# A change to a kernel

A Trainium2 kernel in Tile. Each change is traced through the code before it is run; then its result is given, and at the end why.

## The inputs

From the reference program:

~~~python
kernel_name = 'mk_conv_preact_d4_conv_nchw384_098fb3'
~~~

The reference program's inputs, by name, type and shape:

~~~text
x: float32 [8, 384, 32, 32]
L0_conv_in_proj_w: float32 [1536, 384]
L0_conv_conv_w: float32 [768, 3]
L0_conv_conv_b: float32 [768]
L0_conv_x_proj_w: float32 [56, 768]
L0_conv_dt_proj_w: float32 [768, 24]
L0_conv_dt_proj_b: float32 [768]
L0_conv_A_log: float32 [768, 16]
L0_conv_D: float32 [768]
L0_conv_out_proj_w: float32 [384, 768]
L1_conv_fft_filter: float32 [384, 8, 5]
L1_conv_w_in: float32 [384, 384]
L1_conv_w_dw: float32 [384, 1, 3, 3]
L1_conv_w_out: float32 [384, 192]
L2_conv_ln_w: float32 [384]
L2_conv_ln_b: float32 [384]
L2_conv_in_proj_w: float32 [1536, 384]
L2_conv_conv_w: float32 [768, 3]
L2_conv_conv_b: float32 [768]
L2_conv_x_proj_w: float32 [56, 768]
L2_conv_dt_proj_w: float32 [768, 24]
L2_conv_dt_proj_b: float32 [768]
L2_conv_A_log: float32 [768, 16]
L2_conv_D: float32 [768]
L2_conv_out_proj_w: float32 [384, 768]
L2_conv_mlp_w1: float32 [1536, 384]
L2_conv_mlp_b1: float32 [1536]
L2_conv_mlp_w2: float32 [384, 1536]
L2_conv_mlp_b2: float32 [384]
L3_conv_k: float32 [384, 1, 3, 3]
~~~

## The kernel

This version passes the check below. Parts that the changes do not touch are left out, as marked.

~~~python
from collections import deque
from contextlib import ExitStack
import numpy as np
import concourse.bass as bass
import concourse.tile as tile
from concourse import mybir
from concourse._compat import with_exitstack
F32 = mybir.dt.float32
AF = mybir.ActivationFunctionType
ALU = mybir.AluOpType
PSUM = bass.MemoryType.PSUM
DRAM = bass.MemoryType.DRAM
P = 128
B, C, H, W = 8, 384, 32, 32
L = H * W
KC = C // P
DI = 2 * C
ND = DI // P
NS = 16
R = C // 16
DT0 = 2 * NS
RX = DT0 + 1 + R
T = 512
NCH = L // T
FF = 4 * C
NF = FF // P
Q96 = C // 4
PS = 8
GS = C // 32
GN_EPS = 1e-5
LN_EPS = 1e-5
E8 = 8
NSUB = 4
# ... lines 34 to 43 stand in the diff
def _img(ap):
# ... lines 45 to 60 stand in the diff
        live["ps"] += 1
# ... lines 62 to 67 stand in the diff
            if act_set["now"] != "exp":
                nc.scalar.preload_act_table_set(SET_EXP)
                act_set["now"] = "exp"
# ... lines 71 to 76 stand in the diff
    nc.sync.dma_start(selbc, a["c_selbc"])
    sely = const.tile([P, NSUB, 32], F32, name="sely")
    nc.sync.dma_start(sely, a["c_sely"])
    selr = const.tile([P, NSUB, P], F32, name="selr")
    nc.sync.dma_start(selr, a["c_selr"])
    one_row = const.tile([RX, 1], F32, name="one_row")
    nc.sync.dma_start(one_row, a["c_one"])
    eps_gn = const.tile([P, 1], F32, name="eps_gn")
    nc.vector.memset(eps_gn, GN_EPS)
    eps_ln = const.tile([P, 1], F32, name="eps_ln")
    nc.vector.memset(eps_ln, LN_EPS)
# ... lines 88 to 115 stand in the diff
        act(nmean, ps, AF.Copy, scale=-1.0)
        ps_done()
        yield
        dv = wk.tile([P, KC, 1], F32, tag="gdv", name="gdv", bufs=2)
# ... lines 120 to 131 stand in the diff
        return rstd, nbias
    def group_norm(dst, src, k, stats):
        rstd, nbias = stats
# ... lines 135 to 141 stand in the diff
        w["in"] = wk.tile([P, KC, 2 * DI], F32, tag="w_in", name="w_in")
        for k in range(KC):
            nc.sync.dma_start(w["in"][:, k, :], a[pre + "in_proj"][k * P : (k + 1) * P, :])
        w["x"] = wk.tile([P, ND, RX], F32, tag="w_x", name="w_x")
# ... lines 146 to 165 stand in the diff
            return x
        def load_block(b, h, k):
# ... lines 168 to 216 stand in the diff
                nc.gpsimd.tensor_mul(
                    hal[:, :, 0:2], prev, vec[:, :, 0:1].to_broadcast([P, ND, 2])
# ... lines 219 to 273 stand in the diff
                .unsqueeze(0).to_broadcast([NS, E8, 2 * T]),
            )
        def times(s, i, j, engine, in_=None):
            g = s["g", i]
            engine.tensor_mul(
                g, g if in_ is None else in_,
# ... lines 280 to 286 stand in the diff
                nc.tensor.matmul(
                    dA[:, j, :], selr[rows, sub, :], s["dt"][k][rows, :], start=True, stop=True
                )
            if i % PER_K == PER_K - 1:
# ... lines 291 to 298 stand in the diff
                nc.vector.tensor_tensor_scan(
                    h[:, j, :],
                    dA[:, j, :],
                    g[:, j, :],
                    0.0 if s["c"] == 0 else carry[:, q : q + 1],
# ... lines 304 to 440 stand in the diff
        w1out = p1.tile([Q96, 2, C], F32, name="w1out")
        w1dw = p1.tile([Q96, 4, 9], F32, name="w1dw")
        dft = p1.tile([P, P], F32, name="dft")
        idft = p1.tile([P, P], F32, name="idft")
        gain = p1.tile([P, C], F32, name="gain")
        tp = p1.tile([Q96, 4, H + 2, W + 2], F32, name="tp")
        def load_layer1():
            nc.sync.dma_start(w1in, a["l1_w_in"].rearrange("(k p) o -> p k o", p=P))
            nc.sync.dma_start(w1out, a["l1_w_out"].rearrange("(k p) o -> p k o", p=Q96))
            nc.sync.dma_start(w1dw, a["l1_w_dw"].rearrange("(k p) t -> p k t", p=Q96))
            nc.sync.dma_start(dft, a["c_dft"])
            nc.sync.dma_start(idft, a["c_idft"])
            filt = p1.tile([40, C], F32, tag="tpix", name="filt", bufs=2)
            spread = p1.tile([40, P], F32, tag="spec", name="spread", bufs=2)
            nc.sync.dma_start(filt, a["l1_filter"])
            nc.sync.dma_start(spread, a["c_spread"])
            ps = yield from ps_tile("ps_gain")
            nc.tensor.matmul(ps[:, :C], spread, filt, start=True, stop=True)
            nc.vector.tensor_copy(gain, ps[:, :C])
            ps_done()
# ... lines 461 to 467 stand in the diff
            for hb in range(H // PS):
                xl = p1.tile([P, KC, 2, P], F32, tag="xl", name="xl")
                for k in range(KC):
                    group_norm(
                        xl[:, k].rearrange("p g (h w) -> p h g w", w=2 * PS),
                        x[:, k, hb * 256 : (hb + 1) * 256].rearrange(
                            "p (h g w) -> p h g w", g=2, w=2 * PS
                        ),
                        k,
# ... lines 477 to 522 stand in the diff
                        win = tp[:, j, 16 * hf + t // 3 : 16 * hf + t // 3 + 16,
# ... lines 524 to 559 stand in the diff
        ln_w, ln_b, b1, b2 = (
            vec2[:, 0:3], vec2[:, 3:6], vec2[:, 6 : 6 + NF], vec2[:, 18:21],
# ... lines 562 to 641 stand in the diff
            for k in range(KC):
                for hf in range(2):
                    rows = slice(hf * 512, (hf + 1) * 512)
# ... lines 645 to 653 stand in the diff
                            dw3[:, k, t : t + 1],
                            _img(ps),
# ... lines 656 to 667 stand in the diff
    y, x = np.meshgrid(np.arange(PS), np.arange(PS), indexing="ij")
    rows, spread = [], []
    for l in range(PS // 2 + 1):
        for k in range(PS):
            phase = 2 * np.pi * (k * y + l * x) / PS
            own = l in (0, PS // 2)
            if own and k in (0, PS // 2):
                basis = [np.cos(phase) / PS]
            elif own and k > PS // 2:
                continue
            else:
# ... lines 679 to 690 left out
    spread = np.concatenate([np.stack(spread)] * 2)
    selbc = np.zeros((DT0, 2, NS, E8))
# ... lines 693 to 714 left out
def _blocks(v, p=P):
    v = v.reshape(-1, p, v.shape[1] if v.ndim > 1 else 1)
    return np.ascontiguousarray(v.transpose(1, 0, 2))
def kernel(**inputs):
    import concourse.bacc as bacc
    from concourse.bass_utils import run_bass_kernel_spmd
    g = {k: np.asarray(v) for k, v in inputs.items()}
    def t(v):
        return np.ascontiguousarray(v.T)
    arrays = {"x": np.ascontiguousarray(g["x"].reshape(B, C, L))}
    for n, pre in (("l0_", "L0_conv_"), ("l2_", "L2_conv_")):
        for m in ("in_proj", "out_proj"):
            arrays[n + m] = t(g[f"{pre}{m}_w"])
        xw = g[f"{pre}x_proj_w"]
        arrays[n + "x_proj"] = t(np.concatenate([xw[R:], np.zeros((1, DI), xw.dtype), xw[:R]]))
        arrays[n + "dt_proj"] = np.concatenate(
# ... lines 731 to 738 stand in the diff
    arrays["l1_w_in"] = t(g["L1_conv_w_in"])
    arrays["l1_w_out"] = t(g["L1_conv_w_out"])
    arrays["l1_w_dw"] = np.ascontiguousarray(g["L1_conv_w_dw"].reshape(C, 9))
    arrays["l1_filter"] = t(g["L1_conv_fft_filter"].reshape(C, 40))
    arrays["l2_mlp_w1"] = np.ascontiguousarray(
        g["L2_conv_mlp_w1"].reshape(NF, P, KC, P).transpose(0, 3, 2, 1)
    )
    arrays["l2_mlp_w2"] = np.ascontiguousarray(
        g["L2_conv_mlp_w2"].reshape(KC, P, NF, P).transpose(0, 3, 2, 1)
    )
    arrays["l23_vec"] = np.concatenate(
# ... lines 750 to 759 left out
        axis=1,
# ... lines 761 to 772 left out
~~~

## The check

Each version is built for the chip and then run in the instruction-level simulator with its race detector on. The run must end, and the outputs must be finite and agree with the reference within bounds. A version can fail by a data race, a semaphore race, a deadlock, NaN or inf, wrong values, a read of memory that it has not written, or a refusal by the build. The simulator fills memory that was never written with NaN and refuses most reads of bytes that still belong to an earlier tile. Tile gives a tile its slot at its first write; tiles of one tag take their slots in the order in which the code first writes them, while other ready work may be reordered; a deadlock over slots is found when the kernel is built.

## Change 1, to the kernel above

~~~diff
--- before.py
+++ after.py
@@ -34,10 +34,12 @@
 PAIRS = [(k, s, jp) for k in range(ND) for s in range(NSUB) for jp in range(2)]
 NPAIR = len(PAIRS)
 PER_K = NPAIR // ND
+NH = ND // 2
 AHEAD = 4
-END_RATE = 2
-NDT = 8
-NBANK = 2
+NG = 8
+NDT = 7
+NBANK = 3
+PE_STEP, DVE_STEP = 2.8, 0.9
 SET_EXP = "natural_log_exp_and_others"
 def _flat(ap):
     return ap.rearrange("p a b -> p (a b)")
@@ -45,16 +47,39 @@
     return ap.rearrange("p (h w) -> p h w", w=W)
 def _pool_pair(i):
     return i % 2 == 1
+class Lane:
+    def __init__(self, steps):
+        self.of = deque()
+        self.done, self.steps = 0, steps
+    def add(self, gen):
+        self.of.append(gen)
+    def step(self):
+        while self.of:
+            if next(self.of[0], self) is not self:
+                self.done += 1
+                return
+            self.of.popleft()
 @with_exitstack
 def tile_conv_preact_d4(ctx: ExitStack, tc: tile.TileContext, a: dict, out: bass.AP):
     nc = tc.nc
+    ctx.enter_context(tc.manual_schedule())
     const = ctx.enter_context(tc.tile_pool(name="const", bufs=1))
     dram = ctx.enter_context(tc.tile_pool(name="dram", bufs=1, space=DRAM))
     wk = ctx.enter_context(tc.tile_pool(name="wk", bufs=1))
     psg = ctx.enter_context(tc.tile_pool(name="psg", bufs=NBANK, space=PSUM))
-    psa = ctx.enter_context(tc.tile_pool(name="psa", bufs=2, space=PSUM))
-    psy = ctx.enter_context(tc.tile_pool(name="psy", bufs=2, space=PSUM))
+    psa = ctx.enter_context(tc.tile_pool(name="psa", bufs=1, space=PSUM))
+    psy = ctx.enter_context(tc.tile_pool(name="psy", bufs=1, space=PSUM))
     live = {"ps": 0, "dt": 0}
+    cost = {"pe": 0.0, "dve": 0.0}
+    def mm(out_, lhsT, rhs, start=True, stop=True):
+        cost["pe"] += 0.86 * rhs.free_size() / 512
+        nc.tensor.matmul(out_, lhsT, rhs, start=start, stop=stop)
+    def stt(out_, in0, scalar, in1, op0, op1):
+        cost["dve"] += 0.2 + 1.05e-3 * in0.free_size()
+        nc.vector.scalar_tensor_tensor(out_, in0, scalar, in1, op0, op1)
+    def dve(op, out_, *args):
+        cost["dve"] += 0.15 + 1.05e-3 * args[0].free_size()
+        getattr(nc.vector, op)(out_, *args)
     def ps_tile(name):
         while live["ps"] >= NBANK:
             yield
@@ -62,6 +87,28 @@
         return psg.tile([P, 512], F32, tag="ps", name=name)
     def ps_done():
         live["ps"] -= 1
+    def pipe(units, deep=2):
+        flying = []
+        units = deque(units)
+        while units or flying:
+            for f in list(flying):
+                if f["stages"]:
+                    f["stages"].popleft()(f["ps"])
+                if f["bank"] and (not f["stages"] or f["stages"][0] is None):
+                    f["bank"] = False
+                    ps_done()
+                    if f["stages"]:
+                        f["stages"].popleft()
+                if not f["stages"]:
+                    flying.remove(f)
+            if units and live["ps"] < NBANK and sum(f["bank"] for f in flying) < deep:
+                name, stages = units.popleft()
+                live["ps"] += 1
+                ps = psg.tile([P, 512], F32, tag="ps", name=name)
+                stages[0](ps)
+                flying.append({"stages": deque(stages[1:]), "ps": ps, "bank": True})
+            if units or flying:
+                yield
     act_set = {"now": None}
     def act(out_, in_, func, **kw):
         if func in (AF.Exp, AF.Ln):
@@ -71,6 +118,9 @@
         elif func not in (AF.Identity, AF.Copy, AF.Square, AF.Abs):
             act_set["now"] = func
         nc.scalar.activation(out_, in_, func, **kw)
+    def rsqrt(out_, in_, eps):
+        act(out_, in_, AF.Ln, bias=eps)
+        act(out_, out_, AF.Exp, scale=-0.5)
     gmat = const.tile([P, KC, C], F32, name="gmat")
     nc.sync.dma_start(gmat, a["c_group"].rearrange("(k p) c -> p k c", p=P))
     selbc = const.tile([DT0, 2, P], F32, name="selbc")
@@ -88,28 +138,33 @@
     ln_mean = const.tile([P, P], F32, name="ln_mean")
     nc.vector.memset(ln_mean, 1.0 / C)
     carry = const.tile([P, 2 * NPAIR], F32, name="carry")
+    dAs = psa.tile([P, 2, 2, T], F32, name="dA")
     x_mid = dram.tile([B, C, L], F32, name="x_mid")
     def group_stats(block):
         st = wk.tile([P, KC, 2, 6], F32, tag="st", name="st", bufs=2)
         mv = wk.tile([P, KC, 2], F32, tag="mv", name="mv", bufs=2)
         for h in range(2):
             for k in range(KC):
+                cost["dve"] += 0.7
                 nc.vector.bn_stats(st[:, k, h, :], block(h, k))
                 yield
         for k in range(KC):
             nc.vector.bn_aggr(mv[:, k, :], _flat(st[:, k]))
+        yield
         def group_mean(v):
             ps = yield from ps_tile("ps_gn")
             for m in range(KC):
                 ks = [k for k in range(KC) if abs(k - m) <= 1]
                 for k in ks:
-                    nc.tensor.matmul(
+                    mm(
                         ps[:, m : m + 1],
                         gmat[:, k, m * P : (m + 1) * P],
                         v[:, k, :],
                         start=k == ks[0],
                         stop=k == ks[-1],
                     )
+            cost["pe"] += 1.2
+            yield
             return ps[:, 0:KC].unsqueeze(2)
         ps = yield from group_mean(mv[:, :, 0:1])
         nmean = wk.tile([P, KC, 1], F32, tag="gnm", name="gnm", bufs=2)
@@ -120,12 +175,12 @@
         nc.gpsimd.tensor_add(dv, mv[:, :, 0:1], nmean)
         nc.gpsimd.tensor_mul(dv, dv, dv)
         nc.gpsimd.tensor_add(dv, dv, mv[:, :, 1:2])
+        yield
         ps = yield from group_mean(dv)
+        rstd = wk.tile([P, KC, 1], F32, tag="grstd", name="grstd", bufs=3)
+        rsqrt(rstd, ps, eps_gn)
+        ps_done()
         yield
-        rstd = wk.tile([P, KC, 1], F32, tag="grstd", name="grstd", bufs=3)
-        act(rstd, ps, AF.Sqrt, bias=eps_gn)
-        ps_done()
-        nc.vector.reciprocal(rstd, rstd)
         nbias = wk.tile([P, KC, 1], F32, tag="gnb", name="gnb", bufs=3)
         nc.gpsimd.tensor_mul(nbias, nmean, rstd)
         yield
@@ -135,7 +190,7 @@
         act(dst, src, AF.Identity, scale=rstd[:, k, :], bias=nbias[:, k, :])
     def load_mamba(pre):
         w = {}
-        w["vec"] = wk.tile([P, ND, 5], F32, tag="w_vec", name="w_vec")
+        w["vec"] = wk.tile([P, ND, 4], F32, tag="w_vec", name="w_vec")
         nc.sync.dma_start(w["vec"], a[pre + "vec"])
         w["A"] = wk.tile([P, 2 * NPAIR], F32, tag="w_A", name="w_A")
         nc.sync.dma_start(w["A"], a[pre + "A"])
@@ -146,20 +201,21 @@
         nc.sync.dma_start(w["x"], a[pre + "x_proj"].rearrange("(d p) r -> p d r", p=P))
         w["dt"] = wk.tile([RX, DI], F32, tag="w_dt", name="w_dt")
         nc.sync.dma_start(w["dt"][DT0:RX, :], a[pre + "dt_proj"])
+        w["D"] = wk.tile([P, ND, P], F32, tag="w_D", name="w_D")
+        nc.sync.dma_start(w["D"], a[pre + "D"].rearrange("d p q -> p d q"))
         w["out"] = wk.tile([P, ND, C], F32, tag="w_out", name="w_out")
         nc.sync.dma_start(w["out"], a[pre + "out_proj"].rearrange("(d p) c -> p d c", p=P))
         act(w["A"], w["A"], AF.Exp)
         nc.vector.tensor_scalar_mul(w["A"], w["A"], -1.0)
         return w
-    def mamba_phase(pre, src, normalise, after_out, tail, load_more, after_chunk=None):
+    def mamba_phase(pre, src, normalise, after_out, tail, load_more, n_end, after_chunk=None):
         w = load_mamba(pre)
         vec = w["vec"]
         A = w["A"]
         stats = {}
         xt_of = {}
-        xf_next = {}
         def load_half(b, h):
-            x = wk.tile([P, KC, T], F32, tag="xf", name="xf", bufs=2)
+            x = wk.tile([P, KC, T], F32, tag="xf", name="xf")
             nc.sync.dma_start(
                 x, src[b, :, h * T : (h + 1) * T].rearrange("(k p) l -> p k l", p=P)
             )
@@ -168,49 +224,71 @@
             x = wk.tile([P, T], F32, tag="spm", name="xk", bufs=2)
             nc.sync.dma_start(x, src[b, k * P : (k + 1) * P, h * T : (h + 1) * T])
             return x
+        def project(s, d, at):
+            def run(ps):
+                for k in range(KC):
+                    mm(
+                        ps,
+                        w["in"][:, k, at + d * P : at + (d + 1) * P],
+                        s["xn"][:, k, :],
+                        start=k == 0,
+                        stop=k == KC - 1,
+                    )
+            return run
+        def gates(s):
+            z = s["z"] = [
+                wk.tile([P, NH, T], F32, tag="z", name="z", bufs=2) for _ in range(2)
+            ]
+            def evict(d):
+                return lambda ps: act(z[d // NH][:, d % NH, :], ps, AF.Copy)
+            yield from pipe(
+                ("ps_z", [project(s, d, DI), evict(d)]) for d in range(ND)
+            )
+            for h in range(2):
+                act(_flat(z[h]), _flat(z[h]), AF.Silu)
+            yield
         def front(s):
             b, c = s["b"], s["c"]
+            s["xn"] = load_half(b, c)
             if c == 0:
-                s["xn"] = load_half(b, 0)
+                kept = [load_block(b, 1, k) for k in range(2)]
+                yield
                 stats[b] = yield from group_stats(
-                    lambda h, k: s["xn"][:, k, :] if h == 0 else load_block(b, 1, k)
+                    lambda h, k: s["xn"][:, k, :] if h == 1
+                    else kept[k] if k < 2 else load_block(b, 1, k)
                 )
             else:
-                s["xn"] = load_half(b, c)
+                yield
+                yield
             xn = s["xn"]
             for k in range(KC):
                 group_norm(xn[:, k, :], xn[:, k, :], k, stats[b])
             yield
             if normalise:
                 yield from normalise(xn)
-            u = s["u"] = wk.tile([P, ND, T], F32, tag="u", name="u", bufs=2)
-            xt = xt_of[c] = wk.tile([P, ND, 2], F32, tag="xt", name="xt", bufs=2)
-            for d in range(ND):
-                ps = yield from ps_tile("ps_in")
-                for k in range(KC):
-                    nc.tensor.matmul(
-                        ps,
-                        w["in"][:, k, d * P : (d + 1) * P],
-                        xn[:, k, :],
-                        start=k == 0,
-                        stop=k == KC - 1,
-                    )
-                act(
-                    u[:, d, :], ps, AF.Identity, scale=vec[:, d, 2:3], bias=vec[:, d, 3:4]
-                )
-                if c < NCH - 1:
-                    act(xt[:, d, :], ps[:, T - 2 : T], AF.Copy)
-                for j in (1, 2):
-                    nc.vector.scalar_tensor_tensor(
-                        u[:, d, j:T],
-                        ps[:, 0 : T - j],
-                        vec[:, d, 2 - j : 3 - j],
-                        u[:, d, j:T],
-                        ALU.mult,
-                        ALU.add,
-                    )
-                ps_done()
-                yield
+            uh = s["u"] = [
+                wk.tile([P, NH, T], F32, tag="u", name="u", bufs=4) for _ in range(2)
+            ]
+            u = [uh[d // NH][:, d % NH, :] for d in range(ND)]
+            if c < NCH - 1:
+                xt = xt_of[c] = wk.tile([P, ND, 2], F32, tag="xt", name="xt")
+            def tap(d):
+                def run(ps):
+                    act(u[d], ps, AF.Identity, scale=vec[:, d, 2:3], bias=vec[:, d, 3:4])
+                    if c < NCH - 1:
+                        act(xt[:, d, :], ps[:, T - 2 : T], AF.Copy)
+                return run
+            def taps(d):
+                def run(ps):
+                    for j in (1, 2):
+                        stt(
+                            u[d][:, j:T], ps[:, 0 : T - j], vec[:, d, 2 - j : 3 - j],
+                            u[d][:, j:T], ALU.mult, ALU.add,
+                        )
+                return run
+            yield from pipe(
+                ("ps_in", [project(s, d, 0), tap(d), taps(d)]) for d in range(ND)
+            )
             if c > 0:
                 prev = xt_of[c - 1]
                 hal = wk.tile([P, ND, 3], F32, tag="hal", name="hal")
@@ -219,55 +297,81 @@
                 )
                 nc.gpsimd.tensor_mul(hal[:, :, 2:3], prev[:, :, 1:2], vec[:, :, 1:2])
                 nc.gpsimd.tensor_add(hal[:, :, 0:1], hal[:, :, 0:1], hal[:, :, 2:3])
-                nc.gpsimd.tensor_add(u[:, :, 0:2], u[:, :, 0:2], hal[:, :, 0:2])
-                yield
-            act(_flat(u), _flat(u), AF.Silu)
+                for h in range(2):
+                    nc.gpsimd.tensor_add(
+                        uh[h][:, :, 0:2], uh[h][:, :, 0:2],
+                        hal[:, h * NH : (h + 1) * NH, 0:2],
+                    )
+                yield
+            for h in range(2):
+                act(_flat(uh[h]), _flat(uh[h]), AF.Silu)
             yield
             ps = yield from ps_tile("ps_x")
             for d in range(ND):
-                nc.tensor.matmul(
-                    ps[:RX, :], w["x"][:, d, :], u[:, d, :], start=d == 0, stop=d == ND - 1
-                )
+                mm(ps[:RX, :], w["x"][:, d, :], u[d], start=d == 0, stop=d == ND - 1)
+                if d == NH - 1:
+                    yield
+            yield
             dbc = wk.tile([RX, T], F32, tag="dbc", name="dbc")
             act(dbc, ps[:RX, :], AF.Identity, bias=one_row)
             ps_done()
             yield
-            s["bc"] = wk.tile([P, 2, T], F32, tag="bc", name="bc", bufs=2)
-            for j in range(2):
-                ps = yield from ps_tile("ps_bc")
-                nc.tensor.matmul(ps, selbc[:, j, :], dbc[0:DT0, :], start=True, stop=True)
-                act(s["bc"][:, j, :], ps, AF.Copy)
-                ps_done()
-            yield
-            s["dt"], s["dud"] = [], []
-            for d in range(ND):
-                while live["dt"] >= NDT:
+            bc = s["bc"] = wk.tile([P, 2, T], F32, tag="bc", name="bc", bufs=2)
+            s["dt"], s["dud"] = [None] * ND, [None] * ND
+            def spread(j):
+                return [
+                    lambda ps: mm(ps, selbc[:, j, :], dbc[0:DT0, :]),
+                    lambda ps: act(bc[:, j, :], ps, AF.Copy),
+                ]
+            def step_dt(d):
+                m, dt, du = {}, {}, {}
+                def product(ps):
+                    mm(ps, w["dt"][DT0:RX, d * P : (d + 1) * P], dbc[DT0:RX, :])
+                def log(ps):
+                    v = m[0] = wk.tile([P, T], F32, tag="spm", name="spm", bufs=2)
+                    act(v, ps, AF.Abs)
+                    act(v, v, AF.Exp, scale=-1.0)
+                    act(v, v, AF.Ln, bias=1.0)
+                def plus(ps):
+                    v = s["dt"][d] = wk.tile([P, T], F32, tag="dt", name="dt", bufs=NDT)
+                    stt(v, ps, 0.0, m[0], ALU.max, ALU.add)
+                def times_u(ps):
+                    v = du[0] = wk.tile([P, T], F32, tag="du", name="du", bufs=2)
+                    nc.gpsimd.tensor_mul(v, s["dt"][d], u[d])
+                def spill(ps):
+                    to = dram.tile(
+                        [2, NSUB * E8, 2, T], F32, tag="dud", name="dud", bufs=2 * ND
+                    )
+                    s["dud"][d] = to
+                    for j in range(4):
+                        nc.sync.dma_start(
+                            to[j // 2, :, j % 2, :], du[0][32 * j : 32 * (j + 1), :]
+                        )
+                return [product, log, plus, None, times_u, spill]
+            yield from pipe([("ps_bc", spread(j)) for j in range(2)])
+            yield
+            def when_free():
+                for d in range(ND):
+                    while live["dt"] >= NDT:
+                        yield None
+                    live["dt"] += 1
+                    yield ("ps_dt", step_dt(d))
+            todo = when_free()
+            flying = []
+            for unit in todo:
+                if unit is not None:
+                    flying.append(pipe([unit]))
+                while True:
+                    flying = [f for f in flying if next(f, f) is not f]
                     yield
-                live["dt"] += 1
-                ps = yield from ps_tile("ps_dt")
-                nc.tensor.matmul(
-                    ps, w["dt"][DT0:RX, d * P : (d + 1) * P], dbc[DT0:RX, :],
-                    start=True, stop=True,
-                )
-                m = wk.tile([P, T], F32, tag="spm", name="spm", bufs=2)
-                act(m, ps, AF.Abs)
-                act(m, m, AF.Exp, scale=-1.0)
-                act(m, m, AF.Ln, bias=1.0)
-                yield
-                dt = wk.tile([P, T], F32, tag="dt", name="dt", bufs=NDT)
-                s["dt"].append(dt)
-                nc.vector.scalar_tensor_tensor(dt, ps, 0.0, m, ALU.max, ALU.add)
-                ps_done()
-                du = wk.tile([P, T], F32, tag="du", name="du", bufs=2)
-                nc.gpsimd.tensor_mul(du, dt, u[:, d, :])
-                to = dram.tile([2, NSUB * E8, 2, T], F32, tag="dud", name="dud", bufs=2 * ND)
-                s["dud"].append(to)
-                for j in range(4):
-                    nc.sync.dma_start(to[j // 2, :, j % 2, :], du[32 * j : 32 * (j + 1), :])
+                    if len(flying) < 3:
+                        break
+            while flying:
+                flying = [f for f in flying if next(f, f) is not f]
                 yield
         def begin(s, i):
             k, sub, jp = PAIRS[i]
-            t = s["g", i] = wk.tile([P, 2, T], F32, tag="g", name="g", bufs=7)
+            t = s["g", i] = wk.tile([P, 2, T], F32, tag="g", name="g", bufs=NG)
             nc.sync.dma_start(
                 _flat(t),
                 s["dud"][k][jp, E8 * sub : E8 * (sub + 1)].rearrange("e j t -> e (j t)")
@@ -280,7 +384,7 @@
                 s["bc"][:, j, :].unsqueeze(1).to_broadcast([P, 2, T]),
             )
         def decay(s, i):
-            dA = s["dA", i] = psa.tile([P, 2, T], F32, tag="dA", name="dA")
+            dA = dAs[:, i % 2]
             k, sub, jp = PAIRS[i]
             for j in range(2):
                 rows = slice(32 * (2 * jp + j), 32 * (2 * jp + j + 1))
@@ -291,8 +395,12 @@
                 live["dt"] -= 1
             for j in range(2):
                 act(dA[:, j, :], dA[:, j, :], AF.Exp, scale=A[:, 2 * i + j : 2 * i + j + 1])
+        def keep(s, i, copy):
+            if s["c"] < NCH - 1:
+                h = s["g", i] if _pool_pair(i) else dAs[:, i % 2]
+                copy(carry[:, 2 * i : 2 * i + 2].unsqueeze(2), h[:, :, T - 1 : T])
         def scan(s, i):
-            g, dA = s["g", i], s["dA", i]
+            g, dA = s["g", i], dAs[:, i % 2]
             h = g if _pool_pair(i) else dA
             for j in range(2):
                 q = 2 * i + j
@@ -304,137 +412,124 @@
                     ALU.mult,
                     ALU.add,
                 )
-            if s["c"] < NCH - 1:
-                eng = nc.gpsimd if _pool_pair(i) else nc.vector
-                eng.tensor_copy(carry[:, 2 * i : 2 * i + 2].unsqueeze(2), h[:, :, T - 1 : T])
             if not _pool_pair(i):
+                keep(s, i, nc.vector.tensor_copy)
                 times(s, i, 1, nc.vector, dA)
+        def after_scan(s, i):
+            if _pool_pair(i):
+                keep(s, i, lambda o, v: act(o, v, AF.Copy))
+                times(s, i, 1, nc.gpsimd)
         def gather(s, i):
             k, sub, _ = PAIRS[i]
             if sub == 0:
                 s["y", k] = psy.tile([P, T], F32, tag="y", name="y")
+                nc.tensor.matmul(
+                    s["y", k], w["D"][:, k, :], s["u"][k // NH][:, k % NH, :],
+                    start=True, stop=False,
+                )
             for j in range(4):
                 nc.tensor.matmul(
                     s["y", k][32 * j : 32 * (j + 1), :],
                     sely[:, sub, :],
                     s["g", i - 1 + j // 2][:, j % 2, :],
-                    start=sub == 0,
+                    start=False,
                     stop=sub == NSUB - 1,
                 )
-            del s["g", i], s["g", i - 1], s["dA", i], s["dA", i - 1]
-        def back(s, d):
-            u = s["u"]
-            ps = yield from ps_tile("ps_z")
-            for k in range(KC):
-                nc.tensor.matmul(
-                    ps,
-                    w["in"][:, k, DI + d * P : DI + (d + 1) * P],
-                    s["xn"][:, k, :],
-                    start=k == 0,
-                    stop=k == KC - 1,
-                )
-            yield
-            act(ps, ps, AF.Silu)
-            nc.vector.scalar_tensor_tensor(
-                u[:, d, :], u[:, d, :], vec[:, d, 4:5], s["y", d], ALU.mult, ALU.add
+            del s["g", i], s["g", i - 1]
+        def gate(s, k):
+            nc.vector.tensor_mul(
+                s["u"][k // NH][:, k % NH, :], s["y", k], s["z"][k // NH][:, k % NH, :]
             )
-            nc.vector.tensor_mul(u[:, d, :], u[:, d, :], ps)
-            ps_done()
         xs = {}
         def out_proj(s):
             b, c = s["b"], s["c"]
             if c == 0:
                 x = xs[b] = wk.tile([P, KC, L], F32, tag="x", name="x")
                 nc.sync.dma_start(x, src[b].rearrange("(k p) l -> p k l", p=P))
-            for m in range(KC):
-                ps = yield from ps_tile("ps_out")
-                for d in range(ND):
-                    nc.tensor.matmul(
-                        ps,
-                        w["out"][:, d, m * P : (m + 1) * P],
-                        s["u"][:, d, :],
-                        start=d == 0,
-                        stop=d == ND - 1,
-                    )
-                yield
-                after_out(s, xs[b], m, ps)
-                ps_done()
-            s["free"] = True
+            def part(m, h):
+                def run(ps):
+                    for d in range(h * NH, (h + 1) * NH):
+                        mm(
+                            ps, w["out"][:, d, m * P : (m + 1) * P],
+                            s["u"][h][:, d % NH, :], start=d == 0, stop=d == ND - 1,
+                        )
+                return run
+            yield from pipe(
+                (
+                    "ps_out",
+                    [part(m, 0), part(m, 1), lambda ps, m=m: after_out(s, xs[b], m, ps)],
+                )
+                for m in range(KC)
+            )
         chunks = [{"b": b, "c": c} for b in range(B) for c in range(NCH)]
-        def run(gen):
-            for _ in gen:
-                pass
-        def in_turn(gens):
+        def run(*gens):
             for gen in gens:
-                yield from gen
+                for _ in gen:
+                    pass
         def finish(s):
             yield from out_proj(s)
             if after_chunk:
                 yield from after_chunk(s, xs)
             if s["c"] == NCH - 1:
                 yield from tail(s["b"], xs)
-        class Lane:
-            def __init__(self):
-                self.of = deque()
-            def step(self, times=1):
-                while times > 0 and self.of:
-                    if next(self.of[0], self) is self:
-                        self.of.popleft()
-                    else:
-                        times -= 1
-        run(in_turn([load_more(), front(chunks[0])]))
+        run(load_more(), front(chunks[0]))
         steps = [(s, i) for s in chunks for i in range(NPAIR)]
+        total = len(steps)
+        fronts, ends = Lane(36), Lane(n_end)
+        credit = {"pe": 0.0, "dve": 0.0}
+        def beside(n, i):
+            for key, more in (("pe", PE_STEP), ("dve", DVE_STEP)):
+                credit[key] = min(credit[key] + more, 2 * more)
+            lanes = [fronts, ends]
+            lanes.sort(key=lambda f: f.done / f.steps)
+            for lane in lanes:
+                if lane.of and min(credit.values()) > 0:
+                    cost.update(pe=0.0, dve=0.0)
+                    lane.step()
+                    for key in credit:
+                        credit[key] -= cost[key]
         for t in range(AHEAD):
             begin(*steps[t])
         for t in range(2):
             times(*steps[t], 0, nc.gpsimd)
         decay(*steps[0])
-        fronts, backs, ends = Lane(), Lane(), Lane()
-        total = len(steps)
-        def front_when_free(n):
-            while n > 1 and "free" not in chunks[n - 2]:
-                yield
-            yield from front(chunks[n])
-        def after(t):
-            s, i = steps[t]
-            gather(s, i)
-            k, sub, _ = PAIRS[i]
-            if sub == NSUB - 1:
-                backs.of.append(back(s, k))
-                if k == ND - 1:
-                    while backs.of:
-                        everyone(False)
-                    ends.of.append(finish(s))
-        def everyone(more=True):
-            backs.step()
-            if more or live["ps"] >= NBANK:
-                fronts.step()
-                ends.step(END_RATE)
         for t in range(total):
             s, i = steps[t]
             n = t // NPAIR
-            if i == 0 and n + 1 < len(chunks):
-                fronts.of.append(front_when_free(n + 1))
+            if i == 0:
+                fronts.done = ends.done = 0
+                fronts.add(gates(s))
+                if n + 1 < len(chunks):
+                    fronts.add(front(chunks[n + 1]))
             if i == NPAIR - AHEAD:
                 while fronts.of:
-                    everyone()
+                    fronts.step()
+                    if live["ps"] >= NBANK:
+                        ends.step()
             if t + AHEAD < total:
                 begin(*steps[t + AHEAD])
+            if t > 0:
+                after_scan(*steps[t - 1])
             if t + 2 < total:
                 times(*steps[t + 2], 0, nc.gpsimd)
-            if t > 0 and _pool_pair(steps[t - 1][1]):
-                times(*steps[t - 1], 1, nc.gpsimd)
             if t + 1 < total:
                 decay(*steps[t + 1])
             scan(s, i)
+            if t > 2:
+                p, q = steps[t - 3]
+                if q % PER_K == PER_K - 1:
+                    gate(p, q // PER_K)
+                    if q == NPAIR - 1:
+                        ends.add(finish(p))
+            beside(n, i)
             if t > 1 and i % 2 == 1:
-                after(t - 2)
-            everyone()
-        if _pool_pair(steps[-1][1]):
-            times(*steps[-1], 1, nc.gpsimd)
-        after(total - 1)
-        while backs.of or ends.of:
-            everyone()
+                gather(*steps[t - 2])
+        after_scan(*steps[-1])
+        gather(*steps[-1])
+        gate(steps[-1][0], ND - 1)
+        ends.add(finish(steps[-1][0]))
+        while ends.of:
+            ends.step()
     with ExitStack() as ph:
         p1 = ph.enter_context(tc.tile_pool(name="p1", bufs=1))
         w1in = p1.tile([P, KC, C], F32, name="w1in")
@@ -461,7 +556,38 @@
             nc.gpsimd.memset(tp.rearrange("p k h w -> p (k h w)"), 0.0)
         def residual0(s, x, m, ps):
             xc = x[:, m, s["c"] * T : (s["c"] + 1) * T]
-            nc.vector.tensor_add(xc, ps, xc)
+            dve("tensor_add", xc, ps, xc)
+        def patch_pair(xl, hb, pp):
+            got = {}
+            def pixels(ps):
+                for k in range(KC):
+                    mm(
+                        ps[:, :C], xl[:, k, pp, :], w1in[:, k, :],
+                        start=k == 0, stop=k == KC - 1,
+                    )
+            def keep_pixels(ps):
+                got["t"] = p1.tile([P, C], F32, tag="tpix", name="tpix", bufs=2)
+                act(got["t"], ps[:, :C], AF.Copy)
+            def frequencies(ps):
+                mm(ps[:, :C], dft, got["t"])
+            def filtered(ps):
+                got["s"] = p1.tile([P, C], F32, tag="spec", name="spec", bufs=2)
+                dve("tensor_mul", got["s"], ps[:, :C], gain)
+            def back(ps):
+                for j in range(4):
+                    mm(
+                        ps[:Q96, j * P : (j + 1) * P], got["s"][:, j * Q96 : (j + 1) * Q96],
+                        idft,
+                    )
+            def keep_back(ps):
+                for j in range(4):
+                    act(
+                        tp[:, j, 1 + PS * hb : 1 + PS * (hb + 1),
+                           1 + 2 * PS * pp : 1 + 2 * PS * (pp + 1)],
+                        ps[:Q96, j * P : (j + 1) * P].rearrange("p (h w) -> p h w", w=2 * PS),
+                        AF.Copy,
+                    )
+            return ("ps_t", [pixels, keep_pixels, frequencies, filtered, back, keep_back])
         def layer1(b, xs):
             x = xs[b]
             gn = yield from group_stats(lambda h, k: x[:, k, h * 512 : (h + 1) * 512])
@@ -477,46 +603,10 @@
                         gn,
                     )
                 yield
-                for pp in range(2):
-                    ps = yield from ps_tile("ps_t")
-                    for k in range(KC):
-                        nc.tensor.matmul(
-                            ps[:, :C], xl[:, k, pp, :], w1in[:, k, :],
-                            start=k == 0, stop=k == KC - 1,
-                        )
-                    tpix = p1.tile([P, C], F32, tag="tpix", name="tpix", bufs=2)
-                    act(tpix, ps[:, :C], AF.Copy)
-                    ps_done()
-                    yield
-                    ps = yield from ps_tile("ps_f")
-                    nc.tensor.matmul(ps[:, :C], dft, tpix, start=True, stop=True)
-                    spec = p1.tile([P, C], F32, tag="spec", name="spec", bufs=2)
-                    nc.vector.tensor_mul(spec, ps[:, :C], gain)
-                    ps_done()
-                    yield
-                    ps = yield from ps_tile("ps_i")
-                    for j in range(4):
-                        nc.tensor.matmul(
-                            ps[:Q96, j * P : (j + 1) * P],
-                            spec[:, j * Q96 : (j + 1) * Q96],
-                            idft,
-                            start=True,
-                            stop=True,
-                        )
-                    for j in range(4):
-                        act(
-                            tp[:, j, 1 + PS * hb : 1 + PS * (hb + 1),
-                               1 + 2 * PS * pp : 1 + 2 * PS * (pp + 1)],
-                            ps[:Q96, j * P : (j + 1) * P].rearrange(
-                                "p (h w) -> p h w", w=2 * PS
-                            ),
-                            AF.Copy,
-                        )
-                    ps_done()
-                    yield
+                yield from pipe(patch_pair(xl, hb, pp) for pp in range(2))
             for hf in range(2):
-                gate = {}
-                for j in (0, 2, 1, 3):
+                gate = p1.tile([Q96, 2, 512], F32, tag="acc", name="gate")
+                for j in range(4):
                     ps = yield from ps_tile("ps_dw")
                     acc = _img(ps[:Q96, :])
                     for t in range(9):
@@ -524,36 +614,34 @@
                                  t % 3 : t % 3 + W]
                         if t == 0:
                             act(acc, win, AF.Copy, scale=w1dw[:, j, 0:1])
+                        else:
+                            stt(
+                                _img(gate[:, j, :]) if j < 2 and t == 8 else acc,
+                                win, w1dw[:, j, t : t + 1], acc, ALU.mult, ALU.add,
+                            )
+                        if t % 2 == 0:
                             yield
-                        else:
-                            nc.vector.scalar_tensor_tensor(
-                                acc, win, w1dw[:, j, t : t + 1], acc, ALU.mult, ALU.add
+                    if j >= 2:
+                        dve("tensor_mul", gate[:, j - 2, :], ps[:Q96, :], gate[:, j - 2, :])
+                    ps_done()
+                    if j == 1:
+                        act(_flat(gate), _flat(gate), AF.Gelu)
+                rows = slice(hf * 512, (hf + 1) * 512)
+                def outward(m):
+                    def run(ps):
+                        for j in range(2):
+                            mm(
+                                ps, w1out[:, j, m * P : (m + 1) * P], gate[:, j, :],
+                                start=j == 0, stop=j == 1,
                             )
-                        if t == 4:
-                            yield
-                    if j < 2:
-                        gate[j] = p1.tile([Q96, 512], F32, tag="acc", name="acc", bufs=3)
-                        act(gate[j], ps[:Q96, :], AF.Gelu)
-                    else:
-                        nc.vector.tensor_mul(gate[j - 2], gate[j - 2], ps[:Q96, :])
-                    ps_done()
-                    yield
-                rows = slice(hf * 512, (hf + 1) * 512)
-                for m in range(KC):
-                    ps = yield from ps_tile("ps_o1")
-                    for j in range(2):
-                        nc.tensor.matmul(
-                            ps, w1out[:, j, m * P : (m + 1) * P], gate[j],
-                            start=j == 0, stop=j == 1,
-                        )
-                    yield
-                    nc.vector.tensor_add(x[:, m, rows], ps, x[:, m, rows])
-                    ps_done()
+                    return [run, lambda ps: dve("tensor_add", x[:, m, rows], ps, x[:, m, rows])]
+                yield
+                yield from pipe(("ps_o1", outward(m)) for m in range(KC))
+                yield
                 nc.sync.dma_start(
                     x_mid[b, :, rows].rearrange("(k p) l -> p k l", p=P), x[:, :, rows]
                 )
-                yield
-        mamba_phase("l0_", a["x"], None, residual0, layer1, load_layer1)
+        mamba_phase("l0_", a["x"], None, residual0, layer1, load_layer1, 46)
     with ExitStack() as ph:
         p2 = ph.enter_context(tc.tile_pool(name="p2", bufs=1))
         vec2 = p2.tile([P, 48], F32, name="vec2")
@@ -562,80 +650,104 @@
         )
         dw3 = vec2[:, 21:48].rearrange("p (k t) -> p k t", t=9)
         TH = T // 2
+        NFH = NF // 2
         def load_vec2():
             nc.sync.dma_start(vec2, a["l23_vec"])
             yield
         def layer_norm(xn):
             ps = yield from ps_tile("ps_ln")
             for k in range(KC):
-                nc.tensor.matmul(ps, ln_mean, xn[:, k, :], start=k == 0, stop=k == KC - 1)
+                mm(ps, ln_mean, xn[:, k, :], start=k == 0, stop=k == KC - 1)
             yield
             for k in range(KC):
-                nc.vector.tensor_sub(xn[:, k, :], xn[:, k, :], ps)
+                dve("tensor_sub", xn[:, k, :], xn[:, k, :], ps)
             ps_done()
             yield
             ps = yield from ps_tile("ps_lv")
             for k in range(KC):
                 sq = wk.tile([P, T], F32, tag="spm", name="sq", bufs=2)
                 act(sq, xn[:, k, :], AF.Square)
-                nc.tensor.matmul(ps, ln_mean, sq, start=k == 0, stop=k == KC - 1)
-                yield
-            act(ps, ps, AF.Sqrt, bias=eps_ln)
-            yield
-            nc.vector.reciprocal(ps, ps)
+                yield
+                mm(ps, ln_mean, sq, start=k == 0, stop=k == KC - 1)
+            yield
+            rsqrt(ps, ps, eps_ln)
+            yield
             for k in range(KC):
-                nc.vector.scalar_tensor_tensor(
-                    xn[:, k, :], xn[:, k, :], ln_w[:, k : k + 1], ps, ALU.mult, ALU.mult
-                )
+                stt(xn[:, k, :], xn[:, k, :], ln_w[:, k : k + 1], ps, ALU.mult, ALU.mult)
+            ps_done()
+            yield
+            for k in range(KC):
                 act(xn[:, k, :], xn[:, k, :], AF.Identity, bias=ln_b[:, k : k + 1])
-            ps_done()
             yield
         def keep_t(s, x, m, ps):
             if m == 0:
-                s["t"] = p2.tile([P, KC, T], F32, tag="t3", name="t3")
-            act(s["t"][:, m, :], ps, AF.Copy)
+                s["t"] = []
+            s["t"].append(p2.tile([P, T], F32, tag="t", name="t", bufs=4))
+            act(s["t"][m], ps, AF.Copy)
         def mlp(s, xs):
             x = xs[s["b"]]
             for half in range(2):
                 cols = slice(half * TH, (half + 1) * TH)
                 h1 = p2.tile([P, NF, TH], F32, tag="big", name="h1")
-                for f in range(0, NF, 2):
-                    ps = (yield from ps_tile("ps_up")).rearrange("p (q t) -> p q t", t=TH)
-                    for q in range(2):
-                        wf = p2.tile([P, KC, P], F32, tag="mw1", name="mw1", bufs=3)
-                        nc.sync.dma_start(wf, a["l2_mlp_w1"][f + q])
-                        for k in range(KC):
-                            nc.tensor.matmul(
-                                ps[:, q, :], wf[:, k, :], s["t"][:, k, cols],
-                                start=k == 0, stop=k == KC - 1,
+                w1, w2 = {}, {}
+                def load_up(f):
+                    w1[f] = p2.tile([P, KC, P], F32, tag="mw1", name="mw1", bufs=4)
+                    nc.sync.dma_start(w1[f], a["l2_mlp_w1"][f])
+                def load_down(m, g):
+                    w2[m, g] = p2.tile([P, NFH, P], F32, tag="mw2", name="mw2", bufs=3)
+                    nc.sync.dma_start(w2[m, g], a["l2_mlp_w2"][m][:, g * NFH : (g + 1) * NFH, :])
+                def up(f):
+                    def run(ps):
+                        for q in range(2):
+                            if f + 2 + q < NF:
+                                load_up(f + 2 + q)
+                            for k in range(KC):
+                                mm(
+                                    ps[:, q * TH : (q + 1) * TH], w1[f + q][:, k, :],
+                                    s["t"][k][:, cols], start=k == 0, stop=k == KC - 1,
+                                )
+                    def evict(ps):
+                        for q in range(2):
+                            act(
+                                h1[:, f + q, :], ps[:, q * TH : (q + 1) * TH], AF.Identity,
+                                bias=b1[:, f + q : f + q + 1],
                             )
-                    yield
-                    for q in range(2):
-                        act(h1[:, f + q, :], ps[:, q, :], AF.Gelu, bias=b1[:, f + q : f + q + 1])
-                    ps_done()
-                    yield
-                for m in range(KC):
-                    wm = p2.tile([P, NF, P], F32, tag="mw2", name="mw2", bufs=2)
-                    nc.sync.dma_start(wm, a["l2_mlp_w2"][m])
-                    ps = yield from ps_tile("ps_dn")
-                    for f in range(NF):
-                        nc.tensor.matmul(
-                            ps[:, :TH], wm[:, f, :], h1[:, f, :],
-                            start=f == 0, stop=f == NF - 1,
-                        )
-                    yield
-                    at = s["c"] * T + half * TH
-                    xc = x[:, m, at : at + TH]
-                    nc.vector.scalar_tensor_tensor(
-                        xc, ps[:, :TH], b2[:, m : m + 1], xc, ALU.add, ALU.add
-                    )
-                    ps_done()
-                    yield
+                    return [run, evict]
+                for f in range(2):
+                    load_up(f)
+                yield
+                yield from pipe(("ps_up", up(f)) for f in range(0, NF, 2))
+                todo = [(m, g) for m in range(KC) for g in range(2)]
+                for q in range(2):
+                    load_down(*todo[q])
+                for q in range(2):
+                    part = _flat(h1[:, q * NFH : (q + 1) * NFH, :])
+                    act(part, part, AF.Gelu)
+                yield
+                def down(m):
+                    def sum_up(g):
+                        def run(ps):
+                            q = todo.index((m, g)) + 2
+                            if q < len(todo):
+                                load_down(*todo[q])
+                            for f in range(NFH):
+                                mm(
+                                    ps[:, :TH], w2[m, g][:, f, :], h1[:, g * NFH + f, :],
+                                    start=g == 0 and f == 0, stop=g == 1 and f == NFH - 1,
+                                )
+                        return run
+                    def add(ps):
+                        at = s["c"] * T + half * TH
+                        xc = x[:, m, at : at + TH]
+                        stt(xc, ps[:, :TH], b2[:, m : m + 1], xc, ALU.add, ALU.add)
+                    return [sum_up(0), sum_up(1), add]
+                yield from pipe(("ps_dn", down(m)) for m in range(KC))
         def layer3(b, xs):
             x = xs[b]
             gn = yield from group_stats(lambda h, k: x[:, k, h * 512 : (h + 1) * 512])
             xp = p2.tile([P, KC, H + 2, W + 2], F32, tag="big", name="xp")
             nc.gpsimd.memset(xp.rearrange("p k h w -> p (k h w)"), 0.0)
+            yield
             for k in range(KC):
                 group_norm(xp[:, k, 1 : H + 1, 1 : W + 1], _img(x[:, k, :]), k, gn)
             yield
@@ -645,9 +757,9 @@
                     ps = yield from ps_tile("ps_c3")
                     act(ps, x[:, k, rows], AF.Copy)
                     yield
-                    acc = p2.tile([P, 512], F32, tag="acc", name="acc", bufs=2)
+                    acc = p2.tile([P, T], F32, tag="t", name="acc", bufs=4)
                     for t in range(9):
-                        nc.vector.scalar_tensor_tensor(
+                        stt(
                             _img(acc) if t == 8 else _img(ps),
                             xp[:, k, 16 * hf + t // 3 : 16 * hf + t // 3 + 16,
                                t % 3 : t % 3 + W],
@@ -656,12 +768,12 @@
                             ALU.mult,
                             ALU.add,
                         )
-                        if t == 4:
+                        if t % 2 == 1:
                             yield
                     ps_done()
+                    yield
                     nc.sync.dma_start(out[b, k * P : (k + 1) * P, rows], acc)
-                    yield
-        mamba_phase("l2_", x_mid, layer_norm, keep_t, layer3, load_vec2, mlp)
+        mamba_phase("l2_", x_mid, layer_norm, keep_t, layer3, load_vec2, 50, mlp)
 def _constants():
     ch = np.arange(C) // GS
     group = (ch[:, None] == ch[None, :]) / GS
@@ -731,8 +843,9 @@
             [g[f"{pre}dt_proj_b"].reshape(1, DI), t(g[f"{pre}dt_proj_w"])]
         )
         arrays[n + "vec"] = np.concatenate(
-            [_blocks(g[pre + m]) for m in ("conv_w", "conv_b", "D")], axis=2
+            [_blocks(g[pre + m]) for m in ("conv_w", "conv_b")], axis=2
         )
+        arrays[n + "D"] = np.stack([np.diag(v) for v in g[pre + "D"].reshape(ND, P)])
         arrays[n + "A"] = np.ascontiguousarray(
             g[pre + "A_log"].reshape(ND, 4, NSUB, E8, NS).transpose(4, 3, 0, 2, 1)
         ).reshape(P, 2 * NPAIR)
~~~

### Trace

1. The diff, hunk by hunk.
- Constants: `NH = 3`, `NG = 8`, `NDT` 8→7, `NBANK` 2→3.
- Setup: `Lane` moves up; `tc.manual_schedule()`; `psa` and `psy` get bufs 1; wrappers `mm`, `stt`, `dve`.
- `pipe`: staged units on tag `ps`.
- `rsqrt` by Ln then Exp.
- `dAs` [128,2,2,512] as one PSUM tile; `group_stats` gains yields.
- `load_mamba`: `vec` has 4 columns; new `w_D` [128,6,128].
- `xf` bufs 2→1; `gates` with tag `z`; `front` gets `kept`, a new `group_stats` lambda, `u` in halves (bufs 4), `xt` bufs 1, dt stages.
- `decay`, `scan` and `keep` use `dAs[:, i % 2]`.
- `gather` opens with the D matmul; `gate` replaces `back`; `out_proj` is piped.
- Main loop reordered; `front_when_free` removed.
- Layer 1: `patch_pair`, one `gate` tile on tag `acc`.
- Layers 2 and 3: tag `t` bufs 4, `mw1` 4, `mw2` 3, deferred Gelu.
- Host: `D` as diagonal blocks.

2. PSUM space. `psg` takes 3 banks. `dAs` is 2·2·512·4 = 8192 bytes, 4 banks. `psy` takes 1. The total is 8 of 8, so it fits exactly.

3. SBUF growth per partition. `xf` −6 KiB, `z` +12, `u` 24→24, `g` +4, `dt` −2, `w_D` +3: `wk` gains 11 KiB. In `p1`, `acc` goes 6→4. In `p2`, `t3` and `acc` (6+4) become `t` (8), `mw1` +1.5, `mw2` 12→9. The `wk` tags sum to about 150 KiB in the new version (w_in 18, w_x 1.4, w_dt 3, w_D 3, w_out 9, xf 6, spm 4, z 12, u 24, dbc 2, bc 8, dt 14, du 4, g 32, x 12), const about 9, `p1` about 41. That is about 202 KiB against roughly 208. It is tight but about 4 KiB under once the small tiles, a little over 1 KiB, are added; the shape of `selbc` and others are printed.

4. The statistics lambda in `front`, `c == 0`. `s["xn"] = load_half(b, 0)` holds columns 0..511. `kept` holds `load_block(b, 1, 0)` and `load_block(b, 1, 1)`, the second half of the columns. With `h == 0`: k=0 reads `kept[0]`, k=1 `kept[1]`, k=2 a fresh `load_block(b, 1, 2)`. With `h == 1`: `s["xn"][:, k, :]`. The halves swap places in `st[:, k, h, :]`, and `bn_aggr` over `_flat(st[:, k])` combines both equal-sized halves, so the swap is harmless. Tag `spm` has 2 slots; the third block waits for `kept[0]`, whose `bn_stats` was issued two steps earlier. Could the `ends` lane take `spm` meanwhile? `sq` and `spm` are allocated only inside `front`, the same lane, so no.

5. Tag `xf` with one slot. The lane holds `gates(s)` before `front(n+1)`, so all `project(s, d, DI)` reads of `s["xn"]` are issued before the next `load_half`. The slot frees without a later instruction being needed.

6. Tag `xt` with one slot. Only `c == 0` allocates; `c == 1` reads `xt_of[0]` in `hal`. The next allocation is two chunks later, after that read. Safe.

7. Tag `z`, 2 slots, 2 tiles per chunk. `gates(n)` starts at i = 0 through `beside`. The first z write is `evict(0)` in pipe's second step, at i ≥ 1, into `z[0]`, needing the slot of chunk n−1's `z[0]`, last read by `gate(p, 2)` long before. `z[1]` is first written by `evict(3)`, at pipe step 5, so i ≥ 4. Chunk n−1's `gate(p, 5)` is issued at `t − 3 = 47`, i = 2. The release precedes the write in program order.

When is `z` complete? `gate(p, 0)` runs at q = 7, i = 10. `gates` needs 7 pipe passes; the Silu comes in the 7th `next`. Each step costs PE 3·0.86 = 2.58 against a credit of 2.8, but `ends` shares the credit from i = 2. Lanes are sorted by done/steps; fronts at 6/36 versus ends on 46. Trips i = 0, 1: fronts alone, 2 steps. Afterwards the credit, capped at 5.6, falls by 2.58 per project or `part` step; both lanes step when credit stays positive. With two units in flight, `out_proj` costs up to 5.16 per step, and three banks are shared by two pipes of depth 2. Rough run: i=2 fronts at 2/36, ends 0 goes first (part(0,0), 2.58), credit 5.6→3.0, fronts project(2) →0.44. i=3: 3.24; ends: part(0,1), no free bank? Live: ps_out0, ps_z2 (z1 evicted at i=2), so ps_out1 starts: 5.16 → −1.9; fronts skipped. i=4: 0.88; ends 2/46 < 3/36: add, part(1,1), part(2,0): −4.3. i=5: −1.5, none. i=6: 1.3; ends 3/46=.065 < .083: part(2,1) → −1.3. i=7: 1.5; fronts .083 < .087: evict(2), project(3) → −1.1. i=8: 1.7; ends 4/46 first: finishes `out_proj` and goes into the tail, PE cost small; the DVE credit (cap 1.8) pays a `dve` of 0.69 plus `bn_stats` 0.7, remaining positive; fronts: evict(3), project(4) → −0.9. i=9: 1.9; ends 5/46=.109 < 5/36: `bn_stats`, DVE about 0.6; fronts evict(4), project(5). That is 6 steps. At i=10, `gate(p, 0)` is issued before `beside`, and the 7th step with `act(_flat(z[h]), ..., AF.Silu)` has not run.

8. Check of the `out_proj` start. `ends.add(finish(p))` at i = 2 comes before `beside`, as used. `fronts.done = ends.done = 0` at i = 0. Step count check: next 1 project(0); next 2 evict(0), project(1); next 6 evict(4), project(5); next 7 evict(5), pipe ends without a yield, Silu, yield. At i = 3 DVE is unused. At i = 4, `residual0` costs DVE 0.69, irrelevant. At i = 6 ends also adds (m=1). The count stands: for chunk 1 of phase one, fronts has 6 steps at i = 9. In that case `finish(p)` for chunk 0 (c = 0) has no tail: after `out_proj` ends at i = 8, the lane empties. Fronts still steps once per trip: i=8, i=9, total 6.

Recheck of i = 8 credit: after i = 7, 1.54 − 2.58 = −1.04; i = 8 gives 1.76; fronts → −0.82; i = 9 gives 1.98, fronts steps. Trips: 0, 1, 2, 7, 8, 9. So `gate(p, 0)` at i = 10 multiplies `y` by `z[0][:, 0, :]` written by `evict(0)` but not yet passed through Silu. Tile orders dependencies in program order, so the read comes before the Silu write. The bytes are written and finite: channels 0..127 are gated by raw z for every chunk after the first. For phase two, `keep_t` uses `act` with no cost and `mlp` adds PE cost right after `out_proj`, which holds fronts back further, so the same holds.

One check on the initial credit at i = 0: the previous chunk's late trips leave it at most 5.6; a lower value only delays fronts further.

9. `gather`. The D matmul with `start=True` covers all 128 partitions, clearing and setting bits; the four quadrant matmuls accumulate. With one `y` slot, `gate` for k is issued at q+3 before `gather` of the next k in the same trip (i odd, sub 0 at q = 8k+9 from t = 8k+11; gate at 8k+10). No slot cycle.

10. `dAs`. `decay(t+1)` overwrites slot (i+1)%2 after `scan(t−1)`; odd pairs keep `h` in `g`. Ordered by Tile.

11. Tag `u`, 4 slots. `front(n+1)` allocates after `out_proj(n−1)` finished near i = 8. In layer 1, `patch_pair` reuses one bank with start-flagged matmuls. `mlp`: `mw1` holds at most 4 live; `mw2` with two units in flight: (0,0) done, (0,1), (1,0), loads (1,1) then (2,0) after (0,1)'s matmuls. Tag `t` with `acc` stays within the `ends` lane. None blocks.

12. Weighing. No slot cycle or illegal operand was found. The trace-time schedule of steps 7 and 8 is fixed and puts the first gate ahead of the Silu, which should yield finite but wrong values. SBUF space is the lesser risk.

Verdict before the run: it gives wrong values (chance of passing: 14 in 100).

### Result

The version deadlocked.

~~~text
DeadlockException: Deadlock detected!
Tile u_3735 (needed by I-3755, InstActivation from kernel.py::120) is waiting for a slot of tag 'u' (without tag= or offset=, a tile's tag is its name) of pool 'wk' (bufs=4); all of that tag's slots are held by u_1636, u_1637, u_2332, u_2333.
Tile ps_in_3782 (needed by I-3783, InstMatmult from kernel.py::76) is waiting for a slot of tag 'ps' of pool 'psg' (bufs=3); all of that tag's slots are held by ps_dw_3753, ps_in_3738, ps_in_3757.
Tile g_3799 (needed by I-3800, InstDMACopy from kernel.py::375) is waiting for a slot of tag 'g' (without tag= or offset=, a tile's tag is its name) of pool 'wk' (bufs=8); all of that tag's slots are held by g_3644, g_3665, g_3686, g_3703, g_3723, g_3742, g_3765, g_3786.
If the tiles on a line above must be live at the same time, raise bufs= for their tag or give some of them another tag.
  line 882, in kernel: with tile.TileContext(nc) as tc:
~~~

## Trying a fix

The activation `tap` cannot write `u_3735`: two earlier chunks hold all four `u` slots. `front(n+1)` needs chunk n−1's pair, whose last reader is `out_proj(n-1)`. That sits in `ends`, behind any unfinished tail; `ps_dw_3753` shows `layer1` still running there. So the first write of `u` is issued before the matmuls that free its slot. The blocked activation queue also stops `decay`, so `ps_in_3782` and a ninth `g`, `g_3799`, wait. Removing `front_when_free` and `s["free"]` set this off. The repair must order `u` after `out_proj`; waiting just before `u` leaves the statistics early, and the drain must then step `ends`. Steps 7 and 8 found the same slip at `gate`: nothing enforces `gates` finishing first, so it needs a guard too.

~~~diff
--- before.py
+++ after.py
@@ -247,4 +247,5 @@
             for h in range(2):
                 act(_flat(z[h]), _flat(z[h]), AF.Silu)
+            s["gated"] = True
             yield
         def front(s):
@@ -267,4 +268,7 @@
             if normalise:
                 yield from normalise(xn)
+            n = b * NCH + c
+            while n > 1 and "free" not in chunks[n - 2]:
+                yield
             uh = s["u"] = [
                 wk.tile([P, NH, T], F32, tag="u", name="u", bufs=4) for _ in range(2)
@@ -462,4 +466,5 @@
                 for m in range(KC)
             )
+            s["free"] = True
         chunks = [{"b": b, "c": c} for b in range(B) for c in range(NCH)]
         def run(*gens):
@@ -505,5 +510,5 @@
                 while fronts.of:
                     fronts.step()
-                    if live["ps"] >= NBANK:
+                    if live["ps"] >= NBANK or (n > 0 and "free" not in chunks[n - 1]):
                         ends.step()
             if t + AHEAD < total:
@@ -519,4 +524,6 @@
                 p, q = steps[t - 3]
                 if q % PER_K == PER_K - 1:
+                    while "gated" not in p:
+                        fronts.step()
                     gate(p, q // PER_K)
                     if q == NPAIR - 1:
~~~

Every `u` write now follows the old pair's `out_proj`, and every `gate` follows its Silu. Both waits end: the drain steps `ends` until `free` is set, and `ends` holds at most two of three banks, so `gates` can always start a unit. No tile is added. The forced steps move work to other trips, but within a lane the order stays. A hidden fault in phase two remains the main risk; passing is likelier than not. Chance of passing: 73 in 100.

The patched version passed the check.

The run confirms that, with both guards, the version builds, simulates and agrees within bounds. It was not run on a chip. The patch cures the slot cycle: the last readers of `u` are now written before the next write. It gives up input projections ahead of that `out_proj`, and the drain may issue `ends` work in a block. That the fault at `gate` makes the check fail remains unproven. The wait of `ps_in_3782` does not come through `decay` alone: `ps_in_3738` and `ps_in_3757` are freed only after their own `tap` activations, which stand in the blocked queue.

## Why change 1 failed

A slot's last reader must not wait, through its data, another slot or an engine's queue, for the instruction that needs the slot; written behind that instruction, as here, it can. The rule comes from the code and the message. Before the change `front_when_free` held the whole `front` back until `s["free"]`, which protected `u`.

What made the order fail is the backlog: up to the end of `layer1`, the lane passes 4 + 13 + 28 + 50 = 95 yields at least, while `beside` steps a lane at most once per trip, 46 trips in chunk 2 from i = 2 on. So `finish` of chunk 2, added in chunk 3, can stand behind an unfinished `layer1` while `front` of chunk 4 reaches `u`. The drain added an `ends` step only where `live["ps"] >= NBANK`.

The Trainium skill, "PSUM — Partial Sum Buffer", has ScalarE strict FIFO and matmuls in program order.

On a chip. The build stops while the instructions are being ordered, so no program exists and nothing reaches a chip.

The trace in hindsight. Step 11 went wrong: "`front(n+1)` allocates after `out_proj(n−1)` finished near i = 8". That figure came from chunk 1, where `ends` held no earlier tail; it was assumed for all chunks. Step 1 noted "`front_when_free` removed", and no step asked what it guarded. Step 11's "None blocks" and step 12's "No slot cycle" fall with it. Step 9's "in the same trip" is a harmless slip: by its own numbers `gate` comes one trip before that `gather`.

The order of `gate` before Silu in steps 7 and 8 was never shown as a failure: a slot deadlock is found at build, before any values, and the patched version guards both places at once. A recount for chunk 1 also gives six `fronts` steps by i = 9, if `free_size()` is 512, which is not printed. Step 8's "every chunk after the first" was unchecked: in chunk 3 `ends` can still be in `layer1`, with other costs.

To carry over. When a change removes a trace-time wait in a kernel of interleaved generator lanes, find the tag it guarded and count the lane's steps for the chunk with the longest backlog, to see whether the slot's last reader is written before the next tile's first write.
